# A change to a kernel

A Trainium2 kernel in raw Bass. Each change is traced through the code before it is run; then its result is given, and at the end why.

## The inputs

From the reference program:

~~~python
kernel_name = 'mk_xattn_seq_d1_seqx_r4_006ec0'
~~~

The reference program's inputs, by name, type and shape:

~~~text
x: float32 [16, 256, 256]
ctx_1024: float32 [16, 77, 256]
L0_xattn_W_qkv: float32 [768, 256]
L0_xattn_b_qkv: float32 [768]
L0_xattn_W_o: float32 [256, 256]
L0_xattn_b_o: float32 [256]
L0_xattn_ln_gamma: float32 [256]
L0_xattn_ln_beta: float32 [256]
~~~

## The kernel

This version passes the check below. Parts that the changes do not touch are left out, as marked.

~~~python
import math
from contextlib import ExitStack
import concourse.bass as bass
from concourse import mybir
F32 = mybir.dt.float32
F32R = mybir.dt.float32r
BF16 = mybir.dt.bfloat16
FP16 = mybir.dt.float16
I32 = mybir.dt.int32
U32 = mybir.dt.uint32
ALU = mybir.AluOpType
ACT = mybir.ActivationFunctionType
AX = mybir.AxisListType
B, SQ, D, SKV, H = 16, 256, 256, 77, 16
DK = D // H
P = 128
HALVES = 2
HH = H // HALVES
KC = D // P
QT = SQ // P
PAIR = 2 * SQ
PACKED = HH * SKV
TILES = -(-PACKED // P)
WIDE = TILES * P
UNITS = HALVES * TILES // 2
DMAX_HEADS = HH // 2
DMAX = QT * HALVES * 2
VW = DK + 1
VP = 3
GROUP = 4
GROUPS = B // GROUP
GK = GROUP * SKV
KSLOTS = 4
PSLOTS = 4
P32SLOTS = 2
MROWS = 32
LOW_TILES = 3
LN_EPS = 1e-5
SCALE = 1.0 / math.sqrt(DK)
EXP_SHIFT = 10 * math.log(2.0)
NEWTON = 3
# ... lines 42 to 44 left out
LAST_STEP = B + 2
CHAIN = 3 + 3 * NEWTON
def segments():
    out = []
    for t in range(TILES):
        for h in range(HH):
            a, b = max(P * t, SKV * h), min(P * (t + 1), SKV * (h + 1))
            if a < b:
                out.append((t, h, a - P * t, a - SKV * h, b - a, len(out)))
# ... lines 54 to 56 left out
class Step:
    def __init__(self, first, i=None):
        self.first, self.i = first, i
        s = first
        self.scores = 0 <= s < B
        self.maxima = -1 <= s < B - 1
        self.output = 0 <= s - 1 < B
# ... lines 64 to 71 stand in the diff
        return v if self.i is None else self.i * (a * LOOP_STEPS // by) + v
    def wait(self, eng, sem, a, c, by=1):
        if (a * self.first + c) // by > (0 if self.i is None else -1):
            eng.wait_ge(sem, self.lin(a, c, by))
    def batch(self, tensor, back, axis):
        if self.i is None:
            return tensor[self.first - back] if axis == 0 else tensor[:, self.first - back]
        at = bass.ds(self.lin(1, -back), 1)
        return (tensor[at].squeeze(0) if axis == 0 else tensor[:, at].squeeze(1))
def all_steps(eng, emit):
    for s in range(LOOP_FIRST):
        emit(Step(s))
# ... lines 84 to 88 left out
def cross_attention_kernel(nc, xT, x, cT, wqT, wkT, wvT, woT, bias_cols, bias_rows, ident,
                           minus_low, minus_high, out):
    ctx = ExitStack()
    with ctx:
        def sb(name, shape, dt, stack=ctx):
            return stack.enter_context(nc.sbuf_tensor(name, shape, dt))
        def sem(name):
            return ctx.enter_context(nc.semaphore(name))
        wq_h, wq_l = sb("wq_h", [P, KC, D], F32R), sb("wq_l", [P, KC, D], F32R)
        wo_h, wo_l = sb("wo_h", [P, KC, D], F32R), sb("wo_l", [P, KC, D], F32R)
        kT = sb("kT", [P, B, HALVES, 2, SKV], F32R)
        kblk = sb("kblk", [P, KSLOTS, HALVES, 2, WIDE], F32R)
        vparts = sb("vparts", [SKV, B, H, VP, VW], BF16)
        vblk_all = sb("vblk", [P, B * HALVES * NSEG * VP * VW], BF16)
        vblk = vblk_all[:].rearrange("p (b f n v w) -> p b f n v w", f=HALVES, n=NSEG, v=VP, w=VW)
        xT_raw = sb("xT_raw", [P, KC, PAIR], F32)
        xT_h, xT_l = sb("xT_h", [P, KC, PAIR], F32R), sb("xT_l", [P, KC, PAIR], F32R)
        q_low = [sb(f"q_low{n}", [P, HALVES, PAIR], F32R) for n in range(2)]
        q_high = [sb(f"q_high{n}", [P, HALVES, PAIR], F32R) for n in range(2)]
        q_lo = [sb(f"q_lo{n}", [P, HALVES, PAIR], F32R) for n in range(2)]
        ident_sb = sb("ident_sb", [P, P], F32)
        cols_sb = sb("cols_sb", [P, 3 * HALVES], F32)
        bq_sb, bk_sb, bv_sb = (cols_sb[:, HALVES * n:HALVES * (n + 1)] for n in range(3))
# ... lines 112 to 118 stand in the diff
        rs_v, rs_y, rs_t = sb("rs_v", [P, QT], F32), sb("rs_y", [P, 2, QT], F32), sb("rs_t", [P, QT], F32)
        early = ExitStack()
        w_raw = sb("w_raw", [P, 4, KC, D], F32, early)
        wk_h, wk_l = sb("wk_h", [P, KC, D], F32R, early), sb("wk_l", [P, KC, D], F32R, early)
        wv_h, wv_l = sb("wv_h", [P, KC, D], F32R, early), sb("wv_l", [P, KC, D], F32R, early)
        c_raw = sb("c_raw", [P, 2, KC, GK], F32, early)
        c_h, c_l = sb("c_h", [P, 2, KC, GK], F32R, early), sb("c_l", [P, 2, KC, GK], F32R, early)
        vrest = sb("vrest", [SKV, 2, 2, D], F32, early)
        early.close()
        p32 = sb("p32", [P, P32SLOTS, 2, SQ], F32)
        p_h, p_l = sb("p_h", [P, PSLOTS, 2, SQ], FP16), sb("p_l", [P, PSLOTS, 2, SQ], FP16)
        ctx_n = sb("ctx_n", [P, QT, D], F32)
        ctx_h, ctx_l = sb("ctx_h", [P, HALVES, SQ], F32R), sb("ctx_l", [P, HALVES, SQ], F32R)
        y = sb("y", [P, QT, D], F32)
        x_rows = sb("x_rows", [P, 2, QT, D], F32)
        result = sb("result", [P, 2, QT, D], F32)
        def bank(name, shape):
            return ctx.enter_context(nc.psum_tensor(name, shape, F32))
        ps_s = [bank(f"ps_s{n}", [P, 2, SQ]) for n in range(2)]
        ps_acc = [bank(f"ps_acc{n}", [P, 512]) for n in range(2)]
        ps_d = [bank(f"ps_d{n}", [P, 512]) for n in range(2)]
        ps_x = [bank(f"ps_x{n}", [P, 512]) for n in range(2)]
        ld_w = [sem(f"ld_w{n}") for n in range(4)]
        ld_c = [sem(f"ld_c{n}") for n in range(2)]
        ld_cols, ld_rows, ld_ident, ld_minus = sem("ld_cols"), sem("ld_rows"), sem("ld_ident"), sem("ld_minus")
        ld_xT = sem("ld_xT")
        ld_k = [sem(f"ld_k{n}") for n in range(2)]
# ... lines 146 to 152 stand in the diff
        bo_done = sem("bo_done")
        pe_bo, pe_k, pe_v = sem("pe_bo"), sem("pe_k"), sem("pe_v")
        k_hi, k_lo = sem("k_hi"), sem("k_lo")
        v_hi, v_rest1, v_mid, v_low = sem("v_hi"), sem("v_rest1"), sem("v_mid"), sem("v_low")
        x_hi, x_lo = sem("x_hi"), sem("x_lo")
        pe_q, q_hi, q_lo_done = sem("pe_q"), sem("q_hi"), sem("q_lo_done")
        pe_d, max_done, pe_m, m_done = sem("pe_d"), sem("max_done"), sem("pe_m"), sem("m_done")
        pe_s, exp16, rest16 = sem("pe_s"), sem("exp16"), sem("rest16")
        pe_e, rec_done, norm_done = sem("pe_e"), sem("rec_done"), sem("norm_done")
# ... lines 162 to 168 stand in the diff
        x_v = x.rearrange("(b t p) d -> b p t d", p=P, t=QT)
        out_v = out.rearrange("(b t p) d -> b p t d", p=P, t=QT)
        WK, WV, WQ, WO = range(4)
        split_w = {WK: (wk_h, wk_l), WQ: (wq_h, wq_l), WV: (wv_h, wv_l), WO: (wo_h, wo_l)}
        V_TASKS = B // 2
        low_rows, high_rows = slice(P - MROWS, P), slice(0, MROWS)
        low_cols, high_cols = LOW_TILES * P, PACKED - LOW_TILES * P
        v_batch = HALVES * NSEG * VP * VW
        stage = vblk_all[:, (B - 2) * v_batch:].bitcast(F32)
        stage_low = stage[low_rows, 0:HALVES * low_cols].rearrange("p (f c) -> p f c", f=HALVES)
        stage_high = stage[high_rows, 0:HALVES * high_cols].rearrange("p (f c) -> p f c", f=HALVES)
        @block.sync
        def _(sp):
            def load_weight(n, w):
                sp.dma_start(w_raw[:, n], w.rearrange("(k p) n -> p k n", p=P)).then_inc(ld_w[n], 16)
            def load_k(batch, slot):
                for h in range(HH):
                    rows = slice(DK * h, DK * (h + 1))
                    sp.dma_start(
                        kblk[rows, 2 * slot:2 * slot + 2, :, :, SKV * h:SKV * (h + 1)].rearrange("p b f l k -> p (b f l) k").bitcast(F32),
                        kT[rows, bass.ds(batch, 2)].rearrange("p b f l k -> p (b f l) k").bitcast(F32)).then_inc(ld_k[slot], 16)
            def load_v(part):
                sp.wait_ge(cleared_v, part + 1)
                for done in (v_hi, v_mid, v_low):
                    sp.wait_ge(done, V_TASKS // 2 * (part + 1))
                b0, b1 = HALVES * B // 2 * part, HALVES * B // 2 * (part + 1)
                src = vparts[:].rearrange("p b (f h) v w -> p (b f) h (v w)", h=HH)
                dst = vblk.rearrange("p b f n v w -> p (b f) n (v w)")
                for t, h, row, key, n, seg in SEGMENTS:
                    sp.dma_start(dst[row:row + n, b0:b1, seg], src[key:key + n, b0:b1, h]).then_inc(ld_v[part], 16)
            load_weight(WK, wkT)
            sp.dma_start(xT_raw[:], xT_v[:, :, 0:PAIR]).then_inc(ld_xT, 16)
            load_weight(WQ, wqT)
            load_weight(WV, wvT)
            sp.dma_start(stage_low, minus_low).then_inc(ld_minus, 16)
            sp.dma_start(stage_high, minus_high).then_inc(ld_minus, 16)
# ... lines 205 to 223 stand in the diff
                    if s == 2:
                        sp.wait_ge(k_lo, HALVES * GROUPS)
                    S.wait(sp, pe_s, UNITS, 0)
                    load_k(S.lin(1, 2), (s // 2 + 1) % 2)
                if S.scores:
                    if s == 0:
                        sp.wait_ge(pe_v, V_TASKS)
                        sp.wait_ge(pe_bo, 1)
# ... lines 232 to 238 stand in the diff
                sp.wait_ge(st_out[n], 16 * B // 2)
        @block.tensor
        def _(pe):
            def mm(o, w, m, start, stop):
                return nc.tensor.matmul(o, w, m, start=start, stop=stop, skip_group_check=True)
            def three(o, w, m):
                terms = [(a, b, k) for k in range(KC) for a, b in ((0, 0), (0, 1), (1, 0))]
                for n, (a, b, k) in enumerate(terms):
                    ins = mm(o, w(a, k), m(b, k), n == 0, n == len(terms) - 1)
                return ins
            def project_k(g):
                pe.wait_ge(c_lo, g + 1)
                for f in range(HALVES):
                    if g:
# ... lines 253 to 268 stand in the diff
            pe.wait_ge(w_lo, 1)
            project_k(0)
            pe.wait_ge(w_lo, 2)
            pe.wait_ge(x_lo, 1)
            for f in range(HALVES):
# ... lines 274 to 281 stand in the diff
                    return ps_d[((DMAX + 1) * nb + j) % 2]
                def max_scores(j):
                    t, f, n = j // 4, j // 2 % 2, j % 2
                    if j == 0:
                        if nb % 2 == 0:
                            S.wait(pe, ld_k[nb // 2 % 2], 16 * HH, 16 * HH * (5 - nb % 4), by=4)
# ... lines 288 to 294 left out
                    mm(max_bank(j)[:, 0:DMAX_HEADS * SKV], q_low[nb // 2 % 2][:, f, q0:q0 + P],
                       kblk[:, nb % KSLOTS, f, 0, n * DMAX_HEADS * SKV:(n + 1) * DMAX_HEADS * SKV],
                       True, True).then_inc(pe_d, 1)
                def turn_maxima():
                    S.wait(pe, max_done, DMAX, 2 * DMAX)
                    for t in range(QT):
                        ins = nc.tensor.transpose(max_bank(DMAX)[0:MROWS, t * P:(t + 1) * P], maxima[:, t, :], ident_sb[:])
                    ins.then_inc(pe_m, 1)
                def score_tile(u, n):
# ... lines 304 to 309 stand in the diff
                        if s == 0:
                            pe.wait_ge(minus_set, 2)
                    tile = slice(t * P, (t + 1) * P)
                    cols = slice(s % 2 * SQ, (s % 2 + 1) * SQ)
                    q = (q_low if t < LOW_TILES else q_high)[s // 2 % 2][:, f, cols]
                    o = ps_s[(UNITS * s + u) % 2][:, n, :]
                    mm(o, kblk[:, s % KSLOTS, f, 0, tile], q, True, False)
                    mm(o, kblk[:, s % KSLOTS, f, 0, tile], q_lo[s // 2 % 2][:, f, cols], False, False)
                    ins = mm(o, kblk[:, s % KSLOTS, f, 1, tile], q, False, True)
                    if n == 1:
                        ins.then_inc(pe_s, 1)
                def weigh(u, n, back):
# ... lines 322 to 330 left out
                    if g == 0:
                        if s == LOOP_FIRST - 1:
                            pe.wait_ge(ld_v[1], 16 * NSEG)
                        if s == 0:
                            pe.wait_ge(ld_v[0], 16 * NSEG)
                            pe.wait_ge(v_rest1, V_TASKS)
                    for qt in range(QT):
                        at = (qt * HH + heads[0]) * VW
                        o = ps_acc[f][:, at:at + len(heads) * VW].rearrange("p (n w) -> p n w", w=VW)
                        for j, (p, v) in enumerate(((p_h, 0), (p_h, 1), (p_h, 2), (p_l, 0), (p_l, 1))):
                            ins = mm(o, p[:, slot, n, qt * P:(qt + 1) * P],
                                     S.batch(vblk, back, 1)[:, f, s0:s0 + len(heads), v, :],
                                     t == 0 and qt == 0 and j == 0, t == TILES - 1 and qt == QT - 1 and j == 4)
                    if n == 1:
                        ins.then_inc(pe_e, 1)
                def turn_context():
# ... lines 347 to 351 left out
                    for f in range(HALVES):
                        for qt in range(QT):
                            ins = nc.tensor.transpose(ps_x[0][:, f * SQ + qt * P:f * SQ + (qt + 1) * P],
                                                      ctx_n[:, qt, f * P:(f + 1) * P], ident_sb[:])
                    ins.then_inc(pe_t, 1)
                def project_out():
# ... lines 358 to 363 left out
                        pe.wait_ge(w_lo, 4)
                    for qt in range(QT):
                        ins = three(ps_x[1][:, qt * D:(qt + 1) * D],
                                    lambda a, k: (ctx_h, ctx_l)[a][:, k, qt * P:(qt + 1) * P],
                                    lambda b, k: (wo_h, wo_l)[b][:, k, :])
                    ins.then_inc(pe_o, 1)
                def next_q(f):
# ... lines 371 to 378 stand in the diff
                tasks = {(0, 0): 0, (0, 1): 1, (1, 0): 2, (1, 1): 3, (2, 0): 4, (2, 1): 5, (3, 0): 6, (3, 1): 7,
                         (4, 1): DMAX}
                for u in range(UNITS):
                    for part in range(4):
                        if part < 2 and S.scores:
# ... lines 384 to 386 left out
                        if part >= 2 and u >= 2 and S.scores:
# ... lines 388 to 390 left out
                        if (u, part) in tasks and S.maxima:
                            j = tasks[u, part]
                            max_scores(j) if j < DMAX else turn_maxima()
                    if u < 2 and S.project_q:
# ... lines 395 to 415 stand in the diff
            copy, add = ACT.Copy, ACT.Identity
            weights = list(split_w.items())
            def load_context(g):
                act.dma_start(c_raw[:, g % 2], cT_v[:, :, g * GK:(g + 1) * GK]).then_inc(ld_c[g % 2], 16)
# ... lines 420 to 425 stand in the diff
                nc.scalar.activation(hi[:], w_raw[:, w], copy).then_inc(w_hi, 1)
            def context_hi(g):
                act.wait_ge(ld_c[g % 2], 16 * (g // 2 + 1))
                if g >= 2:
                    act.wait_ge(pe_v, 2 * (g - 1))
                nc.scalar.activation(c_h[:, g % 2], c_raw[:, g % 2], copy).then_inc(c_hi, 1)
            def key_hi(g):
                for f in range(HALVES):
                    act.wait_ge(pe_k, HALVES * g + f + 1)
                    nc.scalar.activation(kT[:, GROUP * g:GROUP * (g + 1), f, 0, :],
                                         ps_x[f][:, 0:GK].rearrange("p (b k) -> p b k", k=SKV), add,
                                         bias=bk_sb[:, f:f + 1]).then_inc(k_hi, 1)
            def value_part(v, part):
                return vparts[:, 2 * v:2 * v + 2, :, part, 0:DK].rearrange("p b h w -> p (b h) w")
            def value_hi(v):
                act.wait_ge(pe_v, v + 1)
                nc.scalar.activation(value_part(v, 0), ps_acc[v % 2][0:SKV, :].rearrange("p (n w) -> p n w", w=DK),
                                     copy).then_inc(v_hi, 1)
            def value_mid(v):
                act.wait_ge(v_rest1, v + 1)
                nc.scalar.activation(value_part(v, 1), vrest[:, v % 2].rearrange("p b (h w) -> p (b h) w", w=DK),
                                     copy).then_inc(v_mid, 1)
# ... lines 448 to 465 stand in the diff
                s = S.first
                def exponentials(u):
                    S.wait(act, pe_s, UNITS, u + 1)
# ... lines 469 to 478 stand in the diff
                def write_maxima():
                    S.wait(act, pe_m, 1, 2)
                    if s == -1:
                        act.wait_ge(shift_set, 1)
                    nb = s + 1
                    cols = slice(nb % 2 * SQ, (nb % 2 + 1) * SQ)
                    m = ps_d[((DMAX + 1) * nb + DMAX) % 2][0:MROWS, 0:SQ].unsqueeze(1).broadcast_to([MROWS, HALVES, SQ])
                    nc.scalar.activation(q_low[nb // 2 % 2][low_rows, :, cols], m, add, bias=shift[low_rows, 0:1])
                    nc.scalar.activation(q_high[nb // 2 % 2][high_rows, :, cols], m, add,
                                         bias=shift[high_rows, 0:1]).then_inc(m_done, 1)
                for u in range(UNITS):
                    if u == 4 and S.maxima:
                        write_maxima()
                    if S.scores:
                        exponentials(u)
                    if u < HALVES and S.project_q:
# ... lines 495 to 504 stand in the diff
                        nc.scalar.activation(ctx_h[:], ps_x[0][:].rearrange("p (f q) -> p f q", f=HALVES),
                                             copy).then_inc(ctx_hi, 1)
            def values(g):
                value_hi(2 * g)
                value_hi(2 * g + 1)
                value_mid(2 * g)
                value_mid(2 * g + 1)
            values(0)
            key_hi(1)
            context_hi(2)
# ... lines 515 to 527 stand in the diff
            weights = list(split_w.items())
            v_ = nc.vector
            def lo(out_, whole, hi):
# ... lines 531 to 538 stand in the diff
                lo(low[:], w_raw[:, w], hi[:]).then_inc(w_lo, 1)
            def context_lo(g):
                dve.wait_ge(c_hi, g + 1)
                lo(c_l[:, g % 2], c_raw[:, g % 2], c_h[:, g % 2]).then_inc(c_lo, 1)
            def key_lo(g):
                for f in range(HALVES):
                    dve.wait_ge(k_hi, HALVES * g + f + 1)
                    part = kT[:, GROUP * g:GROUP * (g + 1), f]
                    lo_biased(part[:, :, 1, :], ps_x[f][:, 0:GK].rearrange("p (b k) -> p b k", k=SKV),
                              bk_sb[:, f:f + 1], part[:, :, 0, :]).then_inc(k_lo, 1)
            def value_part(v, part):
                return vparts[:, 2 * v:2 * v + 2, :, part, 0:DK].rearrange("p b h w -> p (b h) w")
            def value_rest(v):
                dve.wait_ge(v_hi, v + 1)
                if v >= 2:
                    dve.wait_ge(v_low, v - 1)
# ... lines 555 to 578 stand in the diff
                def max_of(j):
                    t, f, n = j // 4, j // 2 % 2, j % 2
                    S.wait(dve, pe_d, DMAX, DMAX + j + 1)
                    if j == 0:
                        S.wait(dve, pe_m, 1, 1)
                    h0 = f * HH + n * DMAX_HEADS
# ... lines 585 to 590 stand in the diff
                def normalize(f):
                    S.wait(dve, rec_done, HALVES, f + 1 - HALVES)
                    if f == 0:
                        S.wait(dve, pe_t, 1, -1)
                    v_.tensor_tensor(ctx_n[:, :, f * P:(f + 1) * P].rearrange("p t (h w) -> p t h w", w=DK),
                                     accumulated(f)[:, :, :, 0:DK],
                                     recip[:, f].unsqueeze(3).broadcast_to([P, QT, HH, DK]),
                                     ALU.mult).then_inc(norm_done, 1)
                def residual():
                    S.wait(dve, pe_o, 1, -1)
                    S.wait(dve, x_biased, 1, -1)
                    S.wait(dve, centred, QT, -2 * QT)
                    v_.tensor_tensor(y[:].rearrange("p t d -> p (t d)"), ps_x[1][:],
                                     x_rows[:, s % 2].rearrange("p t d -> p (t d)"), ALU.add).then_inc(y_done, 1)
                    S.wait(dve, y_done, 1, -1)
                def statistics(t):
                    v_.bn_stats(stats[:, t], y[:, t]).then_inc(stats_done, 1)
                def aggregate():
                    for t in range(QT):
                        v_.bn_aggr(meanvar[:, t], stats[:, t]).then_inc(var_done, 1)
                root = rs_y[:, s % 2]
                guess = [
                    lambda: v_.tensor_scalar(rs_v[:], meanvar[:, :, 1], LN_EPS, None, ALU.add),
                    lambda: v_.tensor_scalar(rs_t[:].bitcast(I32), rs_v[:].bitcast(I32), 1, None,
                                             ALU.logical_shift_right),
                    lambda: v_.tensor_scalar(root.bitcast(I32), rs_t[:].bitcast(I32), -1.0, float(0x5F3759DF),
                                             ALU.mult, ALU.add)]
                newton_step = [
                    lambda: v_.scalar_tensor_tensor(rs_t[:], root, -0.5, root, ALU.mult, ALU.mult),
                    lambda: v_.tensor_tensor(rs_t[:], rs_t[:], rs_v[:], ALU.mult),
                    lambda: v_.scalar_tensor_tensor(root, rs_t[:], 1.5, root, ALU.add, ALU.mult)]
                chain = guess + NEWTON * newton_step
                def small(n):
                    if n == 0:
                        S.wait(dve, var_done, QT, -QT)
# ... lines 626 to 632 stand in the diff
                    S.wait(dve, st_out[o], 8, -16 - 8 * o)
                    for t in range(QT):
                        v_.scalar_tensor_tensor(result[:, o, t], y[:, t], meanvar[:, t, 0:1], gamma_sb,
                                                ALU.subtract, ALU.mult).then_inc(centred, 1)
                def context_lo_part():
                    S.wait(dve, ctx_hi, 1, 0)
                    S.wait(dve, pe_o, 1, -1)
                    lo(ctx_l[:], ps_x[0][:].rearrange("p (f q) -> p f q", f=HALVES), ctx_h[:]).then_inc(ctx_lo, 1)
# ... lines 641 to 643 left out
                def when(on, *what):
                    if on:
                        for fn, *args in what:
                            fn(*args)
# ... lines 648 to 658 left out
                if S.norm:
                    S.wait(dve, stats_done, QT, -QT)
                when(S.maxima, (max_of, 4))
                when(S.norm, (aggregate,))
                when(S.output, (normalize, 1))
                when(S.norm, (small, 0))
                when(S.project_q, (queries, 1))
                when(S.norm, (small, 1))
                when(S.maxima, (max_of, 5))
                when(S.norm, (small, 2))
                when(S.maxima, (max_of, 6))
                when(S.norm, (small, 3))
                when(S.norm, (small, 4))
# ... lines 672 to 741 stand in the diff
                            pool.wait_ge(bo_done, 1)
                        g_.tensor_tensor(xr, xr, bo_sb.unsqueeze(1).broadcast_to([P, QT, D]), ALU.add).then_inc(x_biased, 1)
            all_steps(pool, step)
def kernel(x, ctx_1024, L0_xattn_W_qkv, L0_xattn_b_qkv, L0_xattn_W_o, L0_xattn_b_o, L0_xattn_ln_gamma,
# ... lines 746 to 751 left out
    xr = np.asarray(x).reshape(B * SQ, D)
    minus = np.zeros((MROWS, HALVES, PACKED), np.float32)
# ... lines 754 to 766 left out
    ins = [nc.dram_tensor(f"in_{k}", list(a.shape), F32, kind="ExternalInput").ap() for k, a in arrays.items()]
# ... lines 768 to 771 left out
~~~

## The check

Each version is built for the chip and then run in the instruction-level simulator with its race detector on. The run must end, and the outputs must be finite and agree with the reference within bounds. A version can fail by a data race, a semaphore race, a deadlock, NaN or inf, wrong values, a read of memory that it has not written, or a refusal by the build. The simulator fills memory that was never written with NaN and refuses most reads of bytes that still belong to an earlier tile. The race detector takes semaphore waits and drains, with what follows from them, as order. Queue order serves between TensorE's matmuls and transposes, except in the row-tile case below; on another engine it does not order a compute instruction's write after an earlier compute instruction's read, whatever the distance. It also counts as data races, when nothing orders them, two engines on one PSUM bank and 32-partition quadrant, reads included; two matmuls from different row tiles of one tiling mode into one bank and quadrant; and two Pool instructions in which different Q7 cores both read or both write the same 16 partitions, the cores being counted from each operand's start partition. A wait on an engine's compute instruction covers its earlier compute instructions. Most reads of SBUF or PSUM bytes last written under another tensor's name are refused, padding included.

## Change 1, to the kernel above

~~~diff
--- before.py
+++ after.py
@@ -64,8 +64,7 @@
         self.norm = 0 <= s - 2 < B
         self.store = 0 <= s - 3 < B
         self.project_q = s % 2 == 0 and 0 <= s <= B - 4
-        self.load_x = s % 2 == 0 and 0 <= s <= B - 6
-        self.split_x = s % 2 == 1 and -1 <= s <= B - 5
+        self.split_x = s % 2 == 0 and 0 <= s <= B - 6
         self.load_k = s % 2 == 0 and 2 <= s <= B - 4
     def lin(self, a, c, by=1):
         v = (a * self.first + c) // by
@@ -112,7 +111,7 @@
         rows_sb = sb("rows_sb", [P, 3 * D], F32)
         bo_sb, gamma_sb, beta_sb = (rows_sb[:, D * n:D * (n + 1)] for n in range(3))
         maxima = sb("maxima", [P, QT, MROWS], F32)
-        shift = sb("shift", [P, 1], F32)
+        shift, warm = sb("shift", [P, 1], F32), sb("warm", [P, 1], F32)
         recip = sb("recip", [P, HALVES, QT, HH], F32)
         stats = sb("stats", [P, QT, 6], F32)
         meanvar = sb("meanvar", [P, QT, 2], F32)
@@ -146,7 +145,7 @@
         ld_v = [sem(f"ld_v{n}") for n in range(2)]
         ld_x = [sem(f"ld_x{n}") for n in range(2)]
         st_out = [sem(f"st_out{n}") for n in range(2)]
-        cleared_k, cleared_v, cleared_parts, cleared_m = sem("cleared_k"), sem("cleared_v"), sem("cleared_parts"), sem("cleared_m")
+        cleared_k, cleared_v, cleared_parts, cleared_m = [sem(f"cleared_k{n}") for n in range(2)], sem("cleared_v"), sem("cleared_parts"), sem("cleared_m")
         minus_set, shift_set = sem("minus_set"), sem("shift_set")
         w_hi, w_lo = sem("w_hi"), sem("w_lo")
         c_hi, c_lo = sem("c_hi"), sem("c_lo")
@@ -162,7 +161,7 @@
         pe_t, ctx_hi, ctx_lo = sem("pe_t"), sem("ctx_hi"), sem("ctx_lo")
         pe_o, x_biased, y_done = sem("pe_o"), sem("x_biased"), sem("y_done")
         stats_done, var_done, newton = sem("stats_done"), sem("var_done"), sem("newton")
-        centred, scaled, result_done = sem("centred"), sem("scaled"), sem("result_done")
+        centred, scaled, result_done, finished = sem("centred"), sem("scaled"), sem("result_done"), sem("finished")
         block = ctx.enter_context(nc.Block())
         xT_v = xT.rearrange("(k p) q -> p k q", p=P)
         cT_v = cT.rearrange("(k p) q -> p k q", p=P)
@@ -205,19 +204,19 @@
             sp.dma_start(ident_sb[:], ident).then_inc(ld_ident, 16)
             load_weight(WO, woT)
             sp.dma_start(rows_sb[:], bias_rows.partition_broadcast(P)).then_inc(ld_rows, 16)
-            sp.wait_ge(cleared_k, 1)
-            sp.wait_ge(k_lo, HALVES)
-            sp.wait_ge(minus_set, 2)
-            load_k(0, 0)
             sp.wait_ge(x_lo, 1)
             sp.dma_start(xT_raw[:], xT_v[:, :, PAIR:2 * PAIR]).then_inc(ld_xT, 16)
+            sp.wait_ge(cleared_k[0], 1)
+            sp.wait_ge(k_lo, HALVES)
+            load_k(0, 0)
             load_v(0)
+            sp.wait_ge(cleared_k[1], 1)
             load_k(2, 1)
             def step(S):
                 s = S.first
                 if s == 1:
                     load_v(1)
-                if S.load_x:
+                if S.split_x:
                     S.wait(sp, x_lo, 1, 4, by=2)
                     sp.dma_start(xT_raw[:], xT_v[:, :, bass.ds(S.lin(SQ, 4 * SQ), PAIR)]).then_inc(ld_xT, 16)
                 if S.load_k:
@@ -232,7 +231,10 @@
                     S.wait(sp, y_done, 1, -1)
                     sp.dma_start(x_rows[:, s % 2], S.batch(x_v, 0, 0)).then_inc(ld_x[s % 2], 16)
                 if S.store:
-                    S.wait(sp, result_done, 1, -2)
+                    if s < LAST_STEP:
+                        S.wait(sp, result_done, 1, -2)
+                    else:
+                        sp.wait_ge(finished, QT)
                     sp.dma_start(S.batch(out_v, 3, 0), result[:, (s - 3) % 2]).then_inc(st_out[(s - 3) % 2], 16)
             all_steps(sp, step)
             for n in range(2):
@@ -253,16 +255,15 @@
                         pe.wait_ge(k_lo, HALVES * (g - 1) + f + 1)
                     three(ps_x[f][:, 0:GK], lambda a, k: (wk_h, wk_l)[a][:, k, f * P:(f + 1) * P],
                           lambda b, k: (c_h, c_l)[b][:, g % 2, k, :]).then_inc(pe_k, 1)
-            def project_v(g):
-                for n in range(2):
-                    if g:
-                        pe.wait_ge(v_rest1, 2 * g + n - 1)
-                    for j in range(2):
-                        at = (2 * n + j) * SKV
-                        ins = three(ps_acc[n][0:SKV, j * D:(j + 1) * D],
-                                    lambda a, k: (c_h, c_l)[a][:, g % 2, k, at:at + SKV],
-                                    lambda b, k: (wv_h, wv_l)[b][:, k, :])
-                    ins.then_inc(pe_v, 1)
+            def project_v(g, n):
+                if g:
+                    pe.wait_ge(v_rest1, 2 * g + n - 1)
+                for j in range(2):
+                    at = (2 * n + j) * SKV
+                    ins = three(ps_acc[n][0:SKV, j * D:(j + 1) * D],
+                                lambda a, k: (c_h, c_l)[a][:, g % 2, k, at:at + SKV],
+                                lambda b, k: (wv_h, wv_l)[b][:, k, :])
+                ins.then_inc(pe_v, 1)
             def project_q(f):
                 three(ps_x[f][:], lambda a, k: (wq_h, wq_l)[a][:, k, f * P:(f + 1) * P],
                       lambda b, k: (xT_h, xT_l)[b][:, k, :]).then_inc(pe_q, 1)
@@ -274,8 +275,9 @@
                 pe.wait_ge(k_lo, f + 1)
                 project_q(f)
             pe.wait_ge(w_lo, 3)
-            project_v(0)
-            def step(S):
+            project_v(0, 0)
+            project_v(0, 1)
+            def step(S, between={}):
                 s = S.first
                 nb = s + 1
                 def max_bank(j):
@@ -304,6 +306,8 @@
                     f, t = divmod(2 * u + n, TILES)
                     if n == 0:
                         S.wait(pe, exp16, UNITS, u - 1)
+                        if s == 0 and u == 1:
+                            pe.wait_ge(bo_done, 1)
                     if u == 0 and n == 0:
                         S.wait(pe, m_done, 1, 1)
                         S.wait(pe, q_lo_done, 1, 2 - s % 2)
@@ -371,8 +375,6 @@
                     if f == 0:
                         S.wait(pe, x_lo, 1, 4, by=2)
                         S.wait(pe, ctx_lo, 1, -1)
-                        if s == 0:
-                            pe.wait_ge(bo_done, 1)
                     else:
                         S.wait(pe, y_done, 1, -1)
                     project_q(f)
@@ -395,21 +397,25 @@
                         next_q(u)
                     if u == 4 and S.output:
                         project_out()
+                    if u in between:
+                        between[u]()
+            def project_bias():
+                for k in range(KC):
+                    ins = mm(ps_s[1][:, 0, :], bv_sb[:, k:k + 1].to_broadcast([P, P]), w_raw[:, WO, k, :], k == 0, k == KC - 1)
+                ins.then_inc(pe_bo, 1)
             pe.wait_ge(q_lo_done, HALVES)
             project_k(1)
-            project_v(1)
+            project_v(1, 0)
             pe.wait_ge(cleared_m, 1)
             pe.wait_ge(ld_ident, 16)
-            step(Step(-1))
-            for g in range(2, GROUPS):
-                project_k(g)
-                project_v(g)
             pe.wait_ge(ld_cols, 16)
             pe.wait_ge(ld_w[WO], 16)
-            pe.wait_ge(k_lo, HALVES * GROUPS)
-            for k in range(KC):
-                ins = mm(ps_x[0][:, 0:D], bv_sb[:, k:k + 1].to_broadcast([P, P]), w_raw[:, WO, k, :], k == 0, k == KC - 1)
-            ins.then_inc(pe_bo, 1)
+            step(Step(-1), {0: lambda: project_v(1, 1), 1: project_bias, 2: lambda: project_k(2),
+                            3: lambda: project_v(2, 0)})
+            project_v(2, 1)
+            project_k(3)
+            project_v(3, 0)
+            project_v(3, 1)
             all_steps(pe, step)
         @block.scalar
         def _(act):
@@ -420,6 +426,8 @@
             load_context(0)
             act.dma_start(cols_sb[:], bias_cols).then_inc(ld_cols, 16)
             load_context(1)
+            act.wait_ge(shift_set, 1)
+            nc.scalar.activation(warm[:], shift[:], ACT.Exp)
             def weight_hi(n):
                 w, (hi, _) = weights[n]
                 act.wait_ge(ld_w[w], 16)
@@ -448,18 +456,20 @@
             def query_hi(f, slot):
                 nc.scalar.activation(q_low[slot][:, f], ps_x[f][:], add, bias=bq_sb[:, f:f + 1])
                 nc.scalar.activation(q_high[slot][:, f], ps_x[f][:], add, bias=bq_sb[:, f:f + 1]).then_inc(q_hi, 1)
+            def split_x():
+                nc.scalar.activation(xT_h[:], xT_raw[:], copy).then_inc(x_hi, 1)
             weight_hi(0)
             context_hi(0)
             weight_hi(1)
             act.wait_ge(ld_xT, 16)
-            nc.scalar.activation(xT_h[:], xT_raw[:], copy).then_inc(x_hi, 1)
+            split_x()
+            weight_hi(2)
             act.wait_ge(ld_cols, 16)
             key_hi(0)
-            weight_hi(2)
+            context_hi(1)
             for f in range(HALVES):
                 act.wait_ge(pe_q, f + 1)
                 query_hi(f, 0)
-            context_hi(1)
             act.wait_ge(c_lo, 1)
             load_context(2)
             def step(S):
@@ -469,10 +479,8 @@
                     S.wait(act, rest16, UNITS, u + 1 - P32SLOTS)
                     S.wait(act, pe_e, UNITS, u + 1 - PSLOTS)
                     if s == 0 and u == 0:
-                        act.wait_ge(pe_v, V_TASKS)
                         act.wait_ge(pe_bo, 1)
                         act.wait_ge(w_lo, 4)
-                        act.wait_ge(v_low, V_TASKS)
                     n = UNITS * s + u
                     nc.scalar.activation(p32[:, n % P32SLOTS], ps_s[n % 2][:], ACT.Exp, scale=SCALE)
                     nc.scalar.activation(p_h[:, n % PSLOTS], ps_s[n % 2][:], ACT.Exp, scale=SCALE).then_inc(exp16, 1)
@@ -495,10 +503,16 @@
                         S.wait(act, pe_q, 1, 3 + u)
                         S.wait(act, pe_s, UNITS, 0)
                         query_hi(u, (s // 2 + 1) % 2)
-                    if u == 1 and S.split_x:
-                        S.wait(act, ld_xT, 8, 8 * 5)
-                        S.wait(act, pe_q, 1, 3)
-                        nc.scalar.activation(xT_h[:], xT_raw[:], copy).then_inc(x_hi, 1)
+                    if u == 4 and S.split_x:
+                        S.wait(act, ld_xT, 8, 8 * 6)
+                        S.wait(act, pe_q, 1, 4)
+                        split_x()
+                    if u == 1 and S.store and s < LAST_STEP:
+                        S.wait(act, newton, CHAIN, -2 * CHAIN)
+                        S.wait(act, centred, QT, -2 * QT)
+                        for t in range(QT):
+                            r = result[:, (s - 3) % 2, t]
+                            nc.scalar.activation(r, r, copy, scale=rs_y[:, (s - 3) % 2, t:t + 1]).then_inc(scaled, 1)
                     if u == 3 and S.output:
                         S.wait(act, pe_t, 1, 0)
                         S.wait(act, pe_o, 1, -1)
@@ -515,13 +529,19 @@
             act.wait_ge(c_lo, 2)
             load_context(3)
             values(1)
-            step(Step(-1))
+            act.wait_ge(ld_xT, 32)
+            act.wait_ge(pe_q, HALVES)
+            split_x()
             key_hi(2)
             context_hi(3)
-            values(2)
+            weight_hi(3)
+            value_hi(4)
+            value_hi(5)
+            value_mid(4)
+            value_mid(5)
+            step(Step(-1))
             key_hi(3)
             values(3)
-            weight_hi(3)
             all_steps(act, step)
         @block.vector
         def _(dve):
@@ -531,8 +551,9 @@
                 return v_.tensor_tensor(out_, whole, hi.bitcast(F32), ALU.subtract)
             def lo_biased(out_, whole, bias, hi):
                 return v_.scalar_tensor_tensor(out_, whole, bias, hi.bitcast(F32), ALU.add, ALU.subtract)
+            v_.memset(shift[:], -EXP_SHIFT / SCALE).then_inc(shift_set, 1)
+            v_.memset(kblk[:, 0:2].bitcast(F32), 0.0).then_inc(cleared_k[0], 1)
             v_.memset(maxima[:], 0.0).then_inc(cleared_m, 1)
-            v_.memset(shift[:], -EXP_SHIFT / SCALE).then_inc(shift_set, 1)
             def weight_lo(n):
                 w, (hi, low) = weights[n]
                 dve.wait_ge(w_hi, n + 1)
@@ -555,24 +576,23 @@
                 v_.tensor_tensor(vrest[:, v % 2].rearrange("p b (h w) -> p (b h) w", w=DK),
                                  ps_acc[v % 2][0:SKV, :].rearrange("p (n w) -> p n w", w=DK),
                                  value_part(v, 0), ALU.subtract).then_inc(v_rest1, 1)
-            def value_low(v):
-                dve.wait_ge(v_mid, v + 1)
-                v_.tensor_tensor(value_part(v, 2), vrest[:, v % 2].rearrange("p b (h w) -> p (b h) w", w=DK),
-                                 value_part(v, 1), ALU.subtract).then_inc(v_low, 1)
             def query_lo(f, slot):
                 lo_biased(q_lo[slot][:, f], ps_x[f][:], bq_sb[:, f:f + 1], q_high[slot][:, f]).then_inc(q_lo_done, 1)
+            def split_x():
+                lo(xT_l[:], xT_raw[:], xT_h[:]).then_inc(x_lo, 1)
             weight_lo(0)
             context_lo(0)
             weight_lo(1)
             dve.wait_ge(x_hi, 1)
-            lo(xT_l[:], xT_raw[:], xT_h[:]).then_inc(x_lo, 1)
+            split_x()
             dve.wait_ge(ld_cols, 16)
             key_lo(0)
             weight_lo(2)
+            context_lo(1)
             for f in range(HALVES):
                 dve.wait_ge(q_hi, f + 1)
                 query_lo(f, 0)
-            def step(S):
+            def step(S, between={}):
                 s = S.first
                 def accumulated(f):
                     return ps_acc[f][:, 0:QT * HH * VW].rearrange("p (t h w) -> p t h w", t=QT, w=VW)
@@ -585,6 +605,8 @@
                     v_.tensor_reduce(maxima[:, t, h0:h0 + DMAX_HEADS],
                                      ps_d[((DMAX + 1) * (s + 1) + j) % 2][:, 0:DMAX_HEADS * SKV]
                                      .rearrange("p (h k) -> p h k", k=SKV), AX.X, ALU.max).then_inc(max_done, 1)
+                    if j in between:
+                        between[j]()
                 def denominators(f):
                     S.wait(dve, pe_e, UNITS, 0 if f else UNITS // 2 + 1 - UNITS)
                     v_.reciprocal(recip[:, f], accumulated(f)[:, :, :, DK]).then_inc(rec_done, 1)
@@ -626,7 +648,7 @@
                     else:
                         S.wait(dve, newton, CHAIN, n - 2 * CHAIN)
                     if n == 2:
-                        S.wait(dve, scaled, 1, -3)
+                        S.wait(dve, scaled, QT, -3 * QT)
                     chain[n]().then_inc(newton, 1)
                 def centre():
                     o = s % 2
@@ -672,70 +694,82 @@
                 when(S.maxima, (max_of, 7))
                 when(S.output, (context_lo_part,))
                 when(S.norm, (small, 5))
+                when(S.norm, (small, 6), (centre,))
                 if S.split_x:
-                    S.wait(dve, x_hi, 1, 5, by=2)
-                    S.wait(dve, pe_q, 1, 3)
-                    lo(xT_l[:], xT_raw[:], xT_h[:]).then_inc(x_lo, 1)
-                when(S.norm, (small, 6), (centre,))
+                    S.wait(dve, x_hi, 1, 6, by=2)
+                    split_x()
                 when(S.norm, *((small, n) for n in range(7, CHAIN)))
+                if s == LAST_STEP - 1:
+                    dve.wait_ge(newton, CHAIN * B)
+                    for t in range(QT):
+                        r = result[:, (B - 1) % 2, t]
+                        v_.scalar_tensor_tensor(r, r, root[:, t:t + 1], beta_sb, ALU.mult, ALU.add).then_inc(finished, 1)
             def values(g):
                 value_rest(2 * g)
                 value_rest(2 * g + 1)
-                value_low(2 * g)
-                value_low(2 * g + 1)
-            dve.wait_ge(cleared_k, 1)
-            dve.wait_ge(ld_minus, 32)
-            v_.tensor_copy(kblk[low_rows, :, :, 1, 0:low_cols],
-                           stage_low.unsqueeze(1).broadcast_to([MROWS, KSLOTS, HALVES, low_cols])).then_inc(minus_set, 1)
-            v_.tensor_copy(kblk[high_rows, :, :, 1, low_cols:PACKED],
-                           stage_high.unsqueeze(1).broadcast_to([MROWS, KSLOTS, HALVES, high_cols])).then_inc(minus_set, 1)
-            context_lo(1)
+            def set_minus():
+                dve.wait_ge(cleared_k[0], 1)
+                dve.wait_ge(cleared_k[1], 1)
+                dve.wait_ge(ld_minus, 32)
+                v_.tensor_copy(kblk[low_rows, :, :, 1, 0:low_cols],
+                               stage_low.unsqueeze(1).broadcast_to([MROWS, KSLOTS, HALVES, low_cols])).then_inc(minus_set, 1)
+                v_.tensor_copy(kblk[high_rows, :, :, 1, low_cols:PACKED],
+                               stage_high.unsqueeze(1).broadcast_to([MROWS, KSLOTS, HALVES, high_cols])).then_inc(minus_set, 1)
+            def output_bias():
+                dve.wait_ge(ld_rows, 16)
+                dve.wait_ge(pe_bo, 1)
+                v_.tensor_tensor(bo_sb, ps_s[1][:, 0, :], bo_sb, ALU.add).then_inc(bo_done, 1)
+            def split_second_x():
+                dve.wait_ge(x_hi, 2)
+                split_x()
             values(0)
             key_lo(1)
+            set_minus()
             context_lo(2)
-            values(1)
-            step(Step(-1))
-            key_lo(2)
-            context_lo(3)
+            value_rest(2)
+            step(Step(-1), {1: lambda: value_rest(3), 3: split_second_x, 5: lambda: key_lo(2), 7: lambda: context_lo(3)})
             values(2)
+            weight_lo(3)
+            output_bias()
             key_lo(3)
             values(3)
-            weight_lo(3)
-            dve.wait_ge(ld_rows, 16)
-            dve.wait_ge(pe_bo, 1)
-            v_.tensor_tensor(bo_sb, ps_x[0][:, 0:D], bo_sb, ALU.add).then_inc(bo_done, 1)
             all_steps(dve, step)
         @block.gpsimd
         def _(pool):
             g_ = nc.gpsimd
-            g_.memset(kblk[:].bitcast(F32), 0.0).then_inc(cleared_k, 1)
+            g_.memset(kblk[:, 2:KSLOTS].bitcast(F32), 0.0).then_inc(cleared_k[1], 1)
             g_.memset(vparts[:, :, :, 0, DK:VW], 1.0).then_inc(cleared_parts, 1)
             g_.memset(vparts[:, :, :, 1:VP, DK:VW], 0.0).then_inc(cleared_parts, 1)
             words = vblk_all[:].bitcast(U32)
             staged = (B - 2) * v_batch // 2
+            def value_low(v):
+                pool.wait_ge(v_mid, v + 1)
+                g_.tensor_tensor(vparts[:, 2 * v:2 * v + 2, :, 2, 0:DK].rearrange("p b h w -> p (b h) w"),
+                                 vrest[:, v % 2].rearrange("p b (h w) -> p (b h) w", w=DK),
+                                 vparts[:, 2 * v:2 * v + 2, :, 1, 0:DK].rearrange("p b h w -> p (b h) w"),
+                                 ALU.subtract).then_inc(v_low, 1)
             g_.memset(words[:, 0:staged], 0).then_inc(cleared_v, 1)
-            pool.wait_ge(minus_set, 2)
-            g_.memset(words[:, staged:], 0).then_inc(cleared_v, 1)
+            for v in range(V_TASKS):
+                value_low(v)
+                if v == V_TASKS // 2 - 1:
+                    pool.wait_ge(minus_set, 2)
+                    g_.memset(words[:, staged:], 0).then_inc(cleared_v, 1)
             def step(S):
                 s = S.first
                 for u in range(UNITS):
                     if S.scores:
                         n = UNITS * s + u
                         S.wait(pool, exp16, UNITS, u + 1)
+                        if s == 0 and u == 0:
+                            pool.wait_ge(pe_k, HALVES * GROUPS)
                         g_.tensor_tensor(p_l[:, n % PSLOTS], p32[:, n % P32SLOTS], p_h[:, n % PSLOTS],
                                          ALU.subtract).then_inc(rest16, 1)
-                    if u in (1, 2) and S.store:
+                    if u == 2 and S.store and s < LAST_STEP:
                         r = result[:, (s - 3) % 2]
-                        if u == 1:
-                            S.wait(pool, newton, CHAIN, -2 * CHAIN)
-                            S.wait(pool, centred, QT, -2 * QT)
-                            root = rs_y[:, (s - 3) % 2].unsqueeze(2).broadcast_to([P, QT, D])
-                            g_.tensor_tensor(r, r, root, ALU.mult).then_inc(scaled, 1)
-                        else:
-                            S.wait(pool, scaled, 1, -2)
-                            g_.tensor_tensor(r, r, beta_sb.unsqueeze(1).broadcast_to([P, QT, D]),
-                                             ALU.add).then_inc(result_done, 1)
-                    if u == 3 and S.scores:
+                        S.wait(pool, scaled, QT, -2 * QT)
+                        g_.tensor_tensor(r, r, beta_sb.unsqueeze(1).broadcast_to([P, QT, D]),
+                                         ALU.add).then_inc(result_done, 1)
+                    if u == 4 and S.scores:
                         xr = x_rows[:, s % 2]
                         S.wait(pool, ld_x[s % 2], 8, 16 - 8 * (s % 2))
                         if s == 0:
~~~

### Trace

1. Hunks in the diff's order.
 - Step flags: `load_x` goes; `split_x` moves to even s, 0..10.
 - New `warm` [P,1]; `cleared_k` becomes two semaphores; new `finished`.
 - Sync: the second `xT_raw` load comes earlier; `load_k(0,0)` no longer waits on `minus_set`; the last store waits on `finished`.
 - PE: `project_v(g, n)` is cut in two; the bias product moves from `ps_x[0]` to `ps_s[1]`; projections sit inside step -1 through `between`; `next_q` loses its `bo_done` wait; the prologue loses `pe.wait_ge(k_lo, HALVES * GROUPS)`.
 - ACT: Exp warm-up, reordered prologue, scaling by `rs_y` with `scaled` +QT per step, exponentials with fewer waits.
 - DVE: memset of kblk slots 0-1, `set_minus`, `between`, the final scale of batch 15.
 - Pool: memset of slots 2-3, `value_low`, a `pe_k` wait, one multiply removed.

2. Does `load_k(0, 0)` collide with `set_minus`, now that the wait is gone? Head h occupies rows 16h..16h+15 and columns 77h..77h+76. Rows 96-127 are heads 6 and 7, columns 462-615; `set_minus` writes columns 0-383 there. Rows 0-31 are heads 0 and 1, columns 0-153; it writes 384-615. The bytes are disjoint, and `score_tile` still has `pe.wait_ge(minus_set, 2)`. The clears precede `load_k` through `cleared_k[0]` and `cleared_k[1]`.

3. Early memory. From a common base, w_raw is 0-8192, wk 8192-12288, wv 12288-16384, c_raw to 21312, c_h to 26240, c_l to 31168 and vrest to 35264. Then p32 is 0-4096, p_h to 8192, p_l to 12288, ctx_n to 14336, ctx_h to 16384, ctx_l to 18432, y to 20480, x_rows to 24576 and result to 28672. Are the dropped waits needed? p32 and p_h cover only w_raw, guarded by `act.wait_ge(w_lo, 4)` and `pe_bo`. p_l covers wk, guarded by `pool.wait_ge(pe_k, HALVES * GROUPS)`. ctx_n and ctx_h cover wv: ACT met `pe_v` 8 in `value_hi(7)`, and DVE inherits it through `v_hi`. x_rows waits on `pe_v` 8. Nothing new covers vrest, so the `v_low` wait was not needed.

4. x pairs. ACT's second split waits on `ld_xT` 32 and `pe_q` 2. At s=0 the sync engine waits on x_lo 2 and loads columns from 1024, pair 2. ACT then waits on ld_xT 48 and pe_q 4, and DVE on x_hi 3. At s=10 x_lo reaches 8; the last projection, s=12, asks for (12+4)/2 = 8. The counts agree.

5. Output tail. At s=3 ACT waits on newton 12 and centred 2 and uses slot 0 of result and rs_y, the slots of s=2. Pool waits on scaled 2. DVE at s=4 asks for scaled 2*4-6 = 2 before rewriting rs_y slot 0. At s=17 DVE waits on newton 192 = 12*16, which covers its earlier `centre`; `finished` reaches 2, what the last store wants. The ACT scale is a [P,1] fp32 operand in SBUF, which the Trainium skill's ScalarE page lists as a form of scale. This part holds.

6. `value_low` on Pool reads vrest and vparts, both SBUF. Its `v_mid` wait brings ACT's `v_rest1` wait with it. `value_rest(v)` waits on v_low v-1, hence on task v-2, the last user of the same vrest slot. The staged clear still waits on minus_set 2.

7. Is there a deadlock in the prologue? ACT `values(1)` needs pe_v 4, given by `project_v(1, 1)` at PE u=0 of step -1. That needs v_rest1 2, from DVE `values(0)`. DVE `value_rest(3)`, after max_of(1), then gets v_hi 4. `split_second_x`, after max_of(3), needs x_hi 2, which ACT gives after `values(1)`. `project_k(2)` needs c_lo 3 and k_lo 3, 4, done before DVE's step -1. `key_lo(2)` needs k_hi 6 from ACT `key_hi(2)`. `context_lo(3)` needs c_hi 4, given before ACT's step -1. ACT `value_hi(5)` needs pe_v 6, which PE reaches after `turn_maxima`; that needs only max_done 8. No cycle appears.

8. ps_s[1]: `project_bias` writes it in step -1, DVE reads it in `output_bias`, and `score_tile(1, 0)` at s=0 has `pe.wait_ge(bo_done, 1)`. Closed.

9. ps_x after the removed `k_lo` wait. PE now runs `project_k(3)`, `project_v(3, 0)`, `project_v(3, 1)`, then step 0. ACT reads ps_x[0] in `key_hi(3)`, which follows its `step(Step(-1))`. DVE reads it in `key_lo(3)`, which follows `output_bias()`. At the end of u=0 of step 0, `next_q(0)` runs `project_q(0)`, which writes `ps_x[f][:]`, again ps_x[0]. What orders that write after those reads?
 - `S.wait(pe, x_lo, 1, 4, by=2)` asks for x_lo 2, from `split_second_x`, inside DVE's step -1 and before `key_lo(3)`.
 - `S.wait(pe, ctx_lo, 1, -1)` gives -1 at s=0, so no wait is emitted.
 - `project_v(3, 1)` waits on v_rest1 6, which DVE's `values(2)` gives, before `key_lo(3)`.
 - `score_tile(0, ...)` waits on m_done 1 (ACT's step -1, before `key_hi(3)`), q_lo_done 2 and minus_set 2, all early.

10. Other possible cover at u=0: `max_scores(0)` and `(1)` for nb=1. Some of their wait lines are left out. The banks alternate by 9*nb+j, so j=0 follows j=7 of step -1 (max_done 8) and j=1 follows the transposed maxima (m_done 1). Both precede `key_lo(3)`. Reuse of a bank by j=2, at u=1, is the first that calls for max_done 9, a DVE signal after `key_lo(3)`. It comes too late for f=0, though it could cover f=1. The first weigh call of this batch is at u=2 or later, and the `bo_done` wait at u=1 precedes `key_lo(3)` anyway. The removed line `pe.wait_ge(k_lo, HALVES * GROUPS)` was what supplied this order; its bias use moved to ps_s[1], but ps_x[0] is still reused by `next_q(0)`.

11. The conflict is a PE write against DVE and ACT reads of one bank and all its quadrants. The Trainium skill's PSUM page says the hardware does not arbitrate such accesses, and that they must be semaphore-guarded by bank and quadrant. The missing order follows from the semaphores alone, so the detector can meet it whatever the timing. Late reads would also give wrong keys for batches 12-15, but the race comes first.

12. Ranking: the unordered reuse of ps_x[0] in step 0 is the one fault found, and no traced path precedes it with a hang or a refusal. The remaining doubt is the left-out wait lines of `max_scores`. The forecast is a data race between `project_q(0)` in step 0 and `key_hi(3)` / `key_lo(3)`.

Verdict before the run: it fails with a data race (chance of passing: 9 in 100).

### Result

The version failed with a data race.

~~~text
PsumBankConflict: PSUM bank conflict (core 0): PE WRITE(ps_x0) and the earlier Activation READ(ps_x0) both use PSUM bank 6, partitions 0-31, and nothing orders them: the earlier instruction is Activation instruction #41 and engine PE is only synchronized with Activation instructions through #40.
Prior Instruction I-3807 : ACT Activation wait:S[pe_k]>=7 out=[dt.float32r@kT_set+3696:[[4928, 128], [308, 4], [1, 77]]] in=[dt.float32@ps_x0_set:[[512, 128], [1, 308]], dt.float32@cols_sb_set+2:[[6, 128], [1, 1]], 1, 0] func=ActivationFunctionType.Identity  update:S[k_hi]++1
Current Instruction I-600 :  PE Matmult wait:S[x_lo]>=2 out=[dt.float32@ps_x0_set:[[512, 128], [1, 512]]] in=[dt.float32r@xT_h_set:[[1024, 128], [1, 512]], dt.float32r@wq_h_set:[[512, 128], [1, 128]]] start_tensor_calc=True stop_tensor_calc=False tile_size=(128, 128) tile_position=(0, 0) 
~~~

## Trying a fix

Steps 9 and 10 of the trace found this: PE I-600 is `project_q(0)` under x_lo 2; Activation instruction #41, I-3807, is `key_hi(3)` under pe_k 7, on bank 6. The repair must order `next_q(f)` at s=0 after `key_lo(3)`: k_lo 7, then 8.

~~~diff
--- before.py
+++ after.py
@@ -378,4 +378,6 @@
                     else:
                         S.wait(pe, y_done, 1, -1)
+                    if s == 0:
+                        pe.wait_ge(k_lo, HALVES * (GROUPS - 1) + f + 1)
                     project_q(f)
                 tasks = {(0, 0): 0, (0, 1): 1, (1, 0): 2, (1, 1): 3, (2, 0): 4, (2, 1): 5, (3, 0): 6, (3, 1): 7,
~~~

DVE waits for k_hi 7 and 8 before its own reads, so k_lo 7 and 8 order both readers of each ps_x bank before the projection. Neither `key_hi(3)` nor `key_lo(3)` needs anything from PE's step 0, so no cycle arises. `project_k(3)` has already run. ps_acc and ps_s[1] keep their waits on v_rest1 and bo_done. The main risk is a second fault hidden behind this one, perhaps at left-out lines. Chance of passing: 87 in 100.

The patched version passed the check.

The run confirms that k_lo 7 and 8 close the conflict found, and that no second fault shows in the simulator; the patched version was not run on a chip. The patch cures the fault. The wait for 8 at f=1 was not tested alone, and a left-out wait of `max_scores` may already cover it. No other printed place needs the mend.

## Why change 1 failed

The deciding rule comes from the check and from the Trainium skill's PSUM page: two engines on one bank and quadrant must be ordered, reads included. By that page a chip raises `PSUM_COLLISION` if they overlap.

Before the change, PE's `pe.wait_ge(k_lo, HALVES * GROUPS)` stood ahead of the bias product and so ahead of step 0. The `bo_done` wait in `next_q` gave the same order again, since DVE then added the output bias after `key_lo(3)`.

The trace in hindsight. Steps 9 and 10 decided it: the PE waits they name before `next_q(0)` were followed to signals given ahead of `key_hi(3)` or `key_lo(3)`. They do not name the waits of `project_k(3)`, c_lo 4 and k_lo 5 and 6, or v_rest1 5 of `project_v(3, 0)`; those signals also come before `key_lo(3)` and give no cover. Recounted, these hold: v_rest1 6, x_lo 2, the bank parity 9*nb+j, the early-memory sums up to 35264 and 28672, and newton 192. Step 10 had to allow for left-out wait lines of `max_scores`; the message settles that they give no cover at f=0. Its remark that f=1 could be covered stays open, as the message shows only f=0 and the patched version adds a wait for both. That version's pass agrees with the closures in steps 2 to 8.

To carry over. When a setup product moves to another PSUM bank and its waits are dropped or moved with it, check which later writer of the old bank relied on those waits, and follow each remaining wait to whether its signal comes after the bank's last readers.
